# A change to a kernel

A Trainium2 kernel in Tile for eight cores. Each change is traced through the code before it is run; then its result is given, and at the end why.

## The inputs

From the reference program:

~~~python
kernel_name = 'mk_sandwich_d2_jaxref_r4_b7c72c'
~~~

The reference program's inputs, by name, type and shape, before any split over the cores:

~~~text
L0_attn_x: bfloat16 [8, 512, 512]
L0_ffn_factors: bfloat16 [8, 512, 512]
L0_ffn_bias: bfloat16 [512]
L1_attn_norm_scale: bfloat16 [512]
L1_attn_split_scale: bfloat16 [512]
L1_attn_Wq: bfloat16 [512, 512]
L1_attn_Wk: bfloat16 [128, 512]
L1_attn_Wv: bfloat16 [128, 512]
L1_attn_Wo: bfloat16 [512, 512]
L1_ffn_gate_w: bfloat16 [1408, 512]
L1_ffn_up_w: bfloat16 [1408, 512]
L1_ffn_down_w: bfloat16 [512, 1408]
L1_ffn_gate_s: bfloat16 [1408]
L1_ffn_up_s: bfloat16 [1408]
L1_ffn_down_s: bfloat16 [512]
~~~

## The kernel

This version passes the check below.

~~~python
from concourse import bass, mybir
from concourse.masks import make_identity
F32 = mybir.dt.float32
BF = mybir.dt.bfloat16
ACTF = mybir.ActivationFunctionType
OP = mybir.AluOpType
AX = mybir.AxisListType
ALL = ("core_a", "core_b", "hbm")
EPS = 1e-5
NT = 4
D = 512
def input_shard_spec():
    return {
        "L0_attn_x": (ALL, None, None),
        "L0_ffn_factors": (None, ALL, None),
        "L1_attn_Wq": (ALL, None),
        "L1_attn_Wk": (ALL, None),
        "L1_attn_Wv": (ALL, None),
        "L1_attn_Wo": (None, ALL),
        "L1_ffn_gate_w": (ALL, None),
        "L1_ffn_up_w": (ALL, None),
        "L1_ffn_down_w": (None, ALL),
        "L1_ffn_gate_s": (ALL,),
        "L1_ffn_up_s": (ALL,),
    }
def kernel(tc, ins, outs):
    nc = tc.nc
    V, S, G, T = nc.vector, nc.scalar, nc.gpsimd, nc.tensor
    RG = [list(range(8))]
    out = outs[0]
    ins = {k: v[tuple(slice(None) for _ in v.shape)] for k, v in ins.items()}
    sb_cm = tc.tile_pool(name="sb", bufs=1)
    ps_cm = tc.tile_pool(name="ps", bufs=1, space=bass.MemoryType.PSUM)
    with sb_cm as sb, ps_cm as ps:
        def acc(name):
            return ps.tile([128, 512], F32, name=name, tag="acc", bufs=6)
        def sc(name):
            return ps.tile([128, 512], F32, name=name, tag="sc", bufs=2)
        def tp(name):
            return ps.tile([128, 4, 128], BF, name=name, tag="acc", bufs=6)
        def ptile(name, shape, dt=F32, bufs=1, tag=None):
            return sb.tile(shape, dt, name=name, tag=tag or name, bufs=bufs)
        S.preload_act_table_set("natural_log_exp_and_others")
        xt = ptile("xt", [128, NT, D], BF)
        for t in range(NT):
            nc.sync.dma_start(out=xt[:, t, :], in_=ins["L0_attn_x"][0, t * 128:(t + 1) * 128, :])
        fac = ptile("fac", [128, 4, D], BF)
        for a in range(4):
            nc.sync.dma_start(out=fac[:, a, :], in_=ins["L0_ffn_factors"][2 * a:2 * a + 2].rearrange("b d e -> (b d) e"))
        vec = ptile("vec", [128, 128], BF)
        aw = ptile("aw", [128, D], BF)
        wo = ptile("wo", [128, 4, 64], BF)
        gn0 = ptile("gn0", [128, D], BF)
        gn1 = ptile("gn1", [128, D], BF)
        un0 = ptile("un0", [128, D], BF)
        un1 = ptile("un1", [128, D], BF)
        dn = ptile("dn", [128, 4, 176], BF)
        bb = ptile("bb", [128, D], BF)
        warm = ptile("warm", [128, D], BF)
        V.memset(warm[:], 0.0)
        ident = ptile("ident", [128, 128], BF)
        make_identity(nc, ident[:])
        epst = ptile("epst", [128, 1])
        V.memset(epst[:], EPS)
        avg = ptile("avg", [128, 128], BF)
        V.memset(avg[:], 1.0 / D)
        G.memset(vec[:], 0.0)
        nhalf = ptile("nhalf", [128, 1])
        G.memset(nhalf[:], -0.5)
        nc.sync.dma_start(out=vec[0:4, :], in_=ins["L1_attn_norm_scale"].rearrange("(a b) -> a b", b=128))
        nc.sync.dma_start(out=vec[4:8, :], in_=ins["L1_attn_split_scale"].rearrange("(a b) -> a b", b=128))
        nc.sync.dma_start(out=aw[0:64, :], in_=ins["L1_attn_Wq"][:, :])
        nc.sync.dma_start(out=aw[64:80, :], in_=ins["L1_attn_Wk"][:, :])
        nc.sync.dma_start(out=aw[80:96, :], in_=ins["L1_attn_Wv"][:, :])
        nc.sync.dma_start(out=vec[8:12, :], in_=ins["L1_ffn_down_s"].rearrange("(a b) -> a b", b=128))
        for i, nm in enumerate(("L1_ffn_gate_s", "L1_ffn_up_s")):
            nc.sync.dma_start(out=vec[12 + 2 * i:13 + 2 * i, :], in_=ins[nm][0:128].unsqueeze(0))
            nc.sync.dma_start(out=vec[13 + 2 * i:14 + 2 * i, 0:48], in_=ins[nm][128:176].unsqueeze(0))
        nc.sync.dma_start(out=bb[:], in_=ins["L0_ffn_bias"].unsqueeze(0).broadcast_to((128, D)))
        nc.sync.dma_start(out=wo[:], in_=ins["L1_attn_Wo"].rearrange("(b p) h -> p b h", p=128))
        nc.sync.dma_start(out=gn0[:], in_=ins["L1_ffn_gate_w"][0:128, :])
        nc.sync.dma_start(out=gn1[0:48, :], in_=ins["L1_ffn_gate_w"][128:176, :])
        nc.sync.dma_start(out=un0[:], in_=ins["L1_ffn_up_w"][0:128, :])
        nc.sync.dma_start(out=un1[0:48, :], in_=ins["L1_ffn_up_w"][128:176, :])
        nc.sync.dma_start(out=dn[:], in_=ins["L1_ffn_down_w"].rearrange("(b p) i -> p b i", p=128))
        F8 = ptile("F8", [128, 4, D], BF)
        A8 = ptile("A8", [128, 8, 4, 96], BF)
        WO8 = ptile("WO8", [128, 4, D], BF)
        GU8 = ptile("GU8", [128, 8, 4, 352], BF)
        D8 = ptile("D8", [128, 8, D], BF)
        DR8 = ptile("DR8", [128, 3, D], BF)
        OB = [ptile(f"OB{t}", [128, 8, D], BF) for t in range(NT)]
        coll = tc.collective(
            replica_groups=RG, sems=10,
            shared_outs=[F8[:], A8[:], WO8[:], GU8[:], D8[:], DR8[:]] + [o[:] for o in OB])
        cc = coll.__enter__()
        def bcast(dst, src, pat, k, sizes=None):
            inc = cc.remote_dma_broadcast_einops(dst, src, remote_sem=cc.sems[k], repeat=pat, sizes=sizes)
            cc.wait_inc(cc.sems[k], inc, acquire=[dst])
        def run(gens):
            live = [[t0, i, g] for i, (t0, g) in enumerate(gens)]
            while live:
                live.sort(key=lambda e: (e[0], e[1]))
                e = live[0]
                try:
                    e[0] += next(e[2])
                except StopIteration:
                    live.remove(e)
        def small(name, w=1, bufs=4):
            return sb.tile([128, w], F32, name=name, tag=name, bufs=bufs)
        def bn(src, name):
            st = sb.tile([128, 6], F32, name="st", tag="st", bufs=4)
            V.bn_stats(st[:], src)
            mv = small("mv_" + name, 2)
            V.bn_aggr(mv[:], st[:])
            return mv
        def pow_rstd(v, scale, name):
            a = small("pa_" + name)
            G.tensor_scalar(a[:], v, scale, EPS, OP.mult, OP.add)
            r = small("pr_" + name)
            G.tensor_tensor(r[:], a[:], nhalf[:], OP.pow)
            return r
        def act_pow(v, scale, bias, p, name):
            a = small("la_" + name)
            S.activation(a[:], v, ACTF.Ln, scale=scale, bias=bias)
            r = small("lr_" + name)
            S.activation(r[:], a[:], ACTF.Exp, scale=p)
            return r
        def center_evac(p, rows, dst, scale):
            tmp = sb.tile([128, D], BF, name="cev", tag="cev", bufs=2)
            sm = small("cevs")
            S.activation(tmp[0:rows, :], p[0:rows, :], ACTF.Copy, scale=scale, accum_out=sm[0:rows, :])
            mn = small("cevm")
            V.tensor_scalar(mn[0:rows, :], sm[0:rows, :], 1.0 / D, None, OP.mult)
            V.tensor_scalar(dst, tmp[0:rows, :], mn[0:rows, :], None, OP.subtract)
        def keep_warm(n, w=512):
            pz = sc("warmp")
            for _ in range(n):
                T.matmul(pz[:, 0:w], lhsT=warm[:, 0:128], rhs=warm[:, 0:w], start=True, stop=True)
        keep_warm(9)
        sel = ptile("sel", [128, 64], BF)
        h = ptile("h", [128, NT, D], BF)
        Sp = [acc(f"S{i}") for i in range(4)]
        hT = ptile("hT", [128, 4, 512], BF)
        m0, r0 = [], []
        def ln0(t):
            V.tensor_scalar(h[:, t, :], xt[:, t, :], m0[t][:, 0:1], r0[t][:], OP.subtract, OP.mult)
            for i in range(4):
                T.matmul(Sp[i][:], lhsT=h[:, t, i * 128:(i + 1) * 128], rhs=h[:, t, :], start=(t == 0), stop=(t == NT - 1))
        for t in range(NT):
            mv = bn(xt[:, t, :], "x")
            m0.append(mv)
            r0.append(act_pow(mv[:, 1:2], 1.0, epst[:], -0.5, "x"))
            if t == 0:
                V.tensor_tensor(sel[:], ident[:, 0:64], ident[:, 64:128], OP.add)
            if t >= 1:
                ln0(t - 1)
        pF = sc("pF")
        for a in range(4):
            T.matmul(pF[0:64, :], lhsT=sel[:], rhs=fac[:, a, :], start=(a == 0), stop=(a == 3))
        ln0(NT - 1)
        Fm = ptile("Fm", [64, D], BF)
        center_evac(pF, 64, Fm[:], 8.0 ** -0.5)
        bcast(F8[:], Fm[:], "R (k j) e -> S (R j) k e", 0, {"j": 16})
        vT = ptile("vT", [128, 16])
        nsT = ptile("nsT", [128, 4])
        Am0 = ptile("Am0", [128, 4, 96], BF)
        Am = ptile("Am", [128, 4, 96], BF)
        WT = ptile("WT", [128, 4, 512], BF)
        V1 = ptile("V1", [128, 4, 2, 65], BF)
        G.memset(V1[:, :, :, 64:65], 1.0)
        AQ = ptile("AQ", [128, 4, 4, 2, 64], BF)
        AK = ptile("AK", [128, 4, 8, 16], BF)
        def hTt(t, eng):
            p = tp("hTp")
            for j in range(4):
                T.transpose(p[:, j, :], h[:, t, j * 128:(j + 1) * 128], ident[:])
            (V.tensor_copy if eng == "v" else S.copy)(hT[:, :, t * 128:(t + 1) * 128], p[:])
        def gen_soft(i):
            nm = small("nmax")
            V.tensor_reduce(nm[:], Sp[i][:], axis=AX.X, op=OP.max, negate=True)
            yield 0.8
            P = sb.tile([128, D], BF, name="P", tag="P", bufs=3)
            Z = small("Z0")
            S.activation(P[:], Sp[i][:], ACTF.Exp, bias=nm[:], accum_out=Z[:])
            yield 0.8
            rz = small("rz0")
            V.reciprocal(rz[:], Z[:])
            dz = sb.tile([128, 128], BF, name="dz", tag="dz", bufs=3)
            V.tensor_scalar(dz[:], ident[:], rz[:], None, OP.mult)
            yield 0.4
            pw = sc("pw")
            for j in range(4):
                T.matmul(pw[:, j * 128:(j + 1) * 128], lhsT=P[:, j * 128:(j + 1) * 128], rhs=dz[:], start=True, stop=True)
            yield 0.6
            (S.copy if i % 2 == 0 else V.tensor_copy)(WT[:, :, i * 128:(i + 1) * 128], pw[:].rearrange("p (j c) -> p j c", j=4))
        def gen_hT():
            for t in range(NT):
                hTt(t, "v")
                yield 1.0
        def gen_A():
            vp = tp("vp")
            T.transpose(vp[:, 0, :], vec[:], ident[:])
            yield 0.4
            V.tensor_copy(vT[:], vp[:, 0, 0:16])
            V.tensor_tensor(nsT[:], vT[:, 0:4], vT[:, 4:8], OP.mult)
            pA = acc("pA")
            pAv = pA[:, 0:384].rearrange("p (k o) -> p k o", k=4)
            for k in range(4):
                T.matmul(pAv[:, k, :], lhsT=aw[0:96, k * 128:(k + 1) * 128], rhs=ident[0:96, 0:96], start=True, stop=True)
            yield 0.8
            V.tensor_tensor(Am0[:], pAv, nsT[:].unsqueeze(2).broadcast_to((128, 4, 96)), OP.mult)
            yield 0.8
            pC = acc("pC")
            for k in range(4):
                T.matmul(pC[:, 0:96], lhsT=avg[:], rhs=Am0[:, k, :], start=(k == 0), stop=(k == 3))
            yield 0.6
            V.tensor_tensor(Am[:], Am0[:], pC[:, 0:96].unsqueeze(1).broadcast_to((128, 4, 96)), OP.subtract)
            bcast(A8[:].rearrange("p r k o -> p r (k o)"), Am[:].rearrange("p k o -> p (k o)"), "R p f -> S p R f", 1)
            yield 0.1
        def gen_bias():
            bs = small("bs")
            S.activation(bb[:], bb[:], ACTF.Copy, accum_out=bs[:])
            bm = small("bm")
            G.tensor_scalar(bm[:], bs[:], 1.0 / D, None, OP.mult)
            G.tensor_scalar(bb[:], bb[:], bm[:], None, OP.subtract)
            yield 0.1
        def gen_AQ():
            for k in range(4):
                G.tensor_copy(AQ[:, k], A8[:, :, k, 0:64].rearrange("p (g m) o -> p m g o", g=2))
                G.tensor_copy(AK[:, k], A8[:, :, k, 64:80])
                yield 0.8
        run([(0, gen_hT()), (0.3, gen_A()), (6.0, gen_bias())] + [(1.15 * i, gen_soft(i)) for i in range(4)])
        def gen_wo():
            pW = sc("pW")
            for b in range(4):
                T.matmul(pW[0:64, b * 128:(b + 1) * 128], lhsT=wo[:, b, :], rhs=ident[:], start=True, stop=True)
            yield 0.6
            Wom = ptile("Wom", [64, D], BF)
            center_evac(pW, 64, Wom[:], 1.0)
            bcast(WO8[:], Wom[:], "R (k j) e -> S (R j) k e", 2, {"j": 16})
            yield 0.1
        GR = ptile("GR", [128, 4, 2, 3, 8, 16], BF)
        def gen_gu():
            dg = [ptile(f"dgg{i}", [128, 128], BF) for i in range(4)]
            for i in range(4):
                G.tensor_scalar(dg[i][:], ident[:], vT[:, 12 + i:13 + i], None, OP.mult)
            yield 1.0
            GUm = ptile("GUm", [128, 4, 352], BF)
            for k in range(4):
                pg = sc("pg")
                ks = slice(k * 128, (k + 1) * 128)
                T.matmul(pg[:, 0:128], lhsT=gn0[:, ks], rhs=dg[0][:], start=True, stop=True)
                T.matmul(pg[:, 176:304], lhsT=un0[:, ks], rhs=dg[2][:], start=True, stop=True)
                T.matmul(pg[:, 128:176], lhsT=gn1[0:48, ks], rhs=dg[1][0:48, 0:48], start=True, stop=True)
                T.matmul(pg[:, 304:352], lhsT=un1[0:48, ks], rhs=dg[3][0:48, 0:48], start=True, stop=True)
                yield 0.5
                S.copy(GUm[:, k, :], pg[:, 0:352])
                yield 0.7
            bcast(GU8[:].rearrange("p r k o -> p r (k o)"), GUm[:].rearrange("p k o -> p (k o)"), "R p f -> S p R f", 3)
            yield 0.1
        def gen_d():
            dd = [ptile(f"dds{i}", [128, 128], BF) for i in range(4)]
            for i in range(4):
                G.tensor_scalar(dd[i][:], ident[:], vT[:, 8 + i:9 + i], 0.5, OP.mult, OP.mult)
            yield 1.0
            Dm = ptile("Dm", [128, D], BF)
            Drm = ptile("Drm", [48, D], BF)
            for half, (rows, dst) in enumerate(((128, Dm), (48, Drm))):
                pd = sc("pd")
                for b in range(4):
                    T.matmul(pd[0:rows, b * 128:(b + 1) * 128], lhsT=dn[:, b, half * 128:half * 128 + rows], rhs=dd[b][:], start=True, stop=True)
                yield 0.5
                center_evac(pd, rows, dst[:], 1.0)
                yield 0.7
            bcast(D8[:], Dm[:], "R p f -> S p R f", 4)
            bcast(DR8[:], Drm[:], "R (k j) e -> S (R j) k e", 5, {"j": 16})
            yield 0.1
        def gen_gr():
            for k in range(4):
                for u in range(2):
                    c0 = u * 176 + 128
                    G.tensor_copy(GR[:, k, u], GU8[:, :, k, c0:c0 + 48].rearrange("p r (j c) -> p j r c", j=3))
                    yield 0.5
        x1 = ptile("x1", [128, NT, D], BF)
        x2 = ptile("x2", [128, NT, D], BF)
        hin = ptile("hin", [128, NT, D], BF)
        h2T = ptile("h2T", [128, 4, 512], BF)
        qT = ptile("qT", [128, 4, 512], BF)
        kT = ptile("kT", [128, 512], BF)
        negM, s1 = [None] * NT, [None] * NT
        def ssq(src, bias, name):
            j = sb.tile([128, D], BF, name="junk", tag="junk", bufs=3)
            q = small("ssq_" + name)
            if bias is None:
                S.activation(j[:], src, ACTF.Square, accum_out=q[:])
            else:
                S.activation(j[:], src, ACTF.Square, bias=bias, accum_out=q[:])
            return q
        def transpose4(dst, views, eng):
            p = tp("trp")
            for k in range(4):
                T.transpose(p[:, k, :], views[k], ident[:])
            if eng == "v":
                V.tensor_copy(dst, p[:])
            else:
                S.copy(dst, p[:])
        def perm(ap):
            return ap.rearrange("p (k r j) -> p r k j", k=4, j=16)
        def unperm(ap):
            return ap.rearrange("p (r k j) -> p r k j", k=4, j=16)
        def phase_a(t):
            ts = slice(t * 128, (t + 1) * 128)
            pc = acc("ctx")
            for j in range(4):
                T.matmul(pc[:], lhsT=hT[:, j, ts], rhs=WT[:, j, :], start=(j == 0), stop=(j == 3))
            yield 1.2
            mv = bn(pc[:], "c")
            yield 0.8
            r = act_pow(mv[:, 1:2], 1.0, epst[:], -0.5, "c")
            yield 0.7
            V.scalar_tensor_tensor(x1[:, t, :], pc[:], r[:], xt[:, t, :], OP.mult, OP.add)
            sh = ptile(f"sh{t}", [128, 1])
            G.tensor_scalar(sh[:], mv[:, 0:1], r[:], -1.0, OP.mult, OP.mult)
            nM = ptile(f"nM{t}", [128, 1])
            G.tensor_tensor(nM[:], sh[:], m0[t][:, 0:1], OP.subtract)
            s1[t] = sh
            negM[t] = nM
            yield 0.8
            q1 = ssq(x1[:, t, :], nM[:], "x1")
            h1T = sb.tile([128, 4, 128], BF, name="h1T", tag="h1T", bufs=2)
            h1 = sb.tile([128, D], BF, name="h1", tag="h1", bufs=2)
            V.tensor_scalar(perm(h1[:]), unperm(x1[:, t, :]), nM[:], None, OP.add)
            yield 0.4
            transpose4(h1T[:], [h1[:, k * 128:(k + 1) * 128] for k in range(4)], "v")
            yield 0.9
            sd = act_pow(q1[:], 1.0 / D, epst[:], 0.5, "s")
            e1 = small("e1")
            G.tensor_scalar(e1[:], q1[:], EPS / D, EPS * EPS, OP.mult, OP.add)
            pf = acc("ffn0")
            for k in range(4):
                T.matmul(pf[:], lhsT=h1T[:, k, :], rhs=F8[:, k, :], start=(k == 0), stop=False)
            yield 0.4
            dv = sb.tile([128, 128], BF, name="dv", tag="dv", bufs=2)
            V.tensor_scalar(dv[:], ident[:], sd[:], None, OP.mult)
            T.matmul(pf[:], lhsT=dv[:], rhs=bb[:], start=False, stop=True)
            yield 0.9
            q = ssq(pf[:], None, "f")
            r = act_pow(q[:], 1.0 / D, e1[:], -0.5, "f")
            yield 1.4
            V.scalar_tensor_tensor(x2[:, t, :], pf[:], r[:], x1[:, t, :], OP.mult, OP.add)
            yield 0.8
            q = ssq(x2[:, t, :], nM[:], "x2")
            ln = small("ln", 2)
            S.activation(ln[:, 0:1], q[:], ACTF.Ln, scale=1.0 / D)
            S.activation(ln[:, 1:2], q[:], ACTF.Ln, scale=1.0 / D, bias=epst[:])
            su = small("su", 2)
            S.activation(su[:], ln[:], ACTF.Exp, scale=0.5)
            yield 1.4
            dn2 = small("dn2", 2)
            V.scalar_tensor_tensor(dn2[:, 0:1], su[:, 1:2], 1e-8, su[:, 0:1], OP.mult, OP.add)
            rc = small("rc", 2)
            V.reciprocal(rc[:, 0:1], dn2[:, 0:1])
            h2 = sb.tile([128, D], BF, name="h2", tag="h2", bufs=2)
            V.tensor_scalar(h2[:], x2[:, t, :], rc[:, 0:1], None, OP.mult)
            S.activation(rc[:, 1:2], ln[:, 1:2], ACTF.Exp, scale=-0.5)
            G.tensor_scalar(hin[:, t, :], x2[:, t, :], nM[:], rc[:, 1:2], OP.add, OP.mult)
            yield 0.6
            transpose4(h2T[:, :, ts], [h2[:, k * 128:(k + 1) * 128] for k in range(4)], "v")
            yield 0.8
            pk = sc("pk")
            for k in range(4):
                T.matmul(pk[:, 0:128], lhsT=AK[:, k].rearrange("p r o -> p (r o)"), rhs=h2T[:, k, ts], start=(k == 0), stop=(k == 3))
            for k in range(4):
                T.matmul(pk[:, 128:256], lhsT=h2T[:, k, ts], rhs=A8[:, :, k, 80:96], start=(k == 0), stop=(k == 3))
            pq = sc("pq")
            for m in range(4):
                for k in range(4):
                    T.matmul(pq[:, m * 128:(m + 1) * 128], lhsT=AQ[:, k, m].rearrange("p g o -> p (g o)"), rhs=h2T[:, k, ts], start=(k == 0), stop=(k == 3))
            yield 0.7
            S.copy(kT[:, ts], pk[:, 0:128])
            S.copy(V1[:, t, :, 0:64], pk[:, 128:256].rearrange("p (g d) -> p g d", g=2))
            yield 0.8
            S.copy(qT[:, :, ts], pq[:].rearrange("p (m s) -> p m s", m=4))
        run([(4.2 * t, phase_a(t)) for t in range(NT)] + [(0.5, gen_AQ()), (1.0, gen_wo()), (3.0, gen_gu()), (9.0, gen_d()), (16.0, gen_gr())])
        def phase_b(s):
            ss = slice(s * 128, (s + 1) * 128)
            po = [acc(f"po{g}") for g in range(2)]
            prev = None
            def av(m, P2):
                for g in range(2):
                    for tb in range(4):
                        T.matmul(po[g][:, m * 65:(m + 1) * 65], lhsT=P2[g][:, tb, :], rhs=V1[:, tb, g, :], start=(tb == 0), stop=(tb == 3))
            for m in range(4):
                P2 = []
                pp = [sc("sT"), sc("sT")]
                for tb in range(4):
                    for g in range(2):
                        lo = g * 64
                        T.matmul(pp[g][:, tb * 128:(tb + 1) * 128], lhsT=kT[lo:lo + 64, tb * 128:(tb + 1) * 128], rhs=qT[lo:lo + 64, m, ss], start=True, stop=True)
                for g in range(2):
                    pe = sb.tile([128, 4, 128], BF, name="pe", tag="pe", bufs=4)
                    S.activation(pe[:], pp[g][:].rearrange("p (a b) -> p a b", a=4), ACTF.Exp, scale=0.125)
                    P2.append(pe)
                if prev is not None:
                    av(m - 1, prev)
                prev = P2
                yield 1.2
            av(3, prev)
            yield 0.5
            on = sb.tile([128, D], BF, name="on", tag="on", bufs=2)
            for g in range(2):
                pov = po[g][:, 0:260].rearrange("p (m d) -> p m d", m=4)
                rz = small("rz1", 4)
                V.reciprocal(rz[:], pov[:, :, 64])
                V.tensor_tensor(on[:].rearrange("p (k r j) -> p r k j", k=4, j=16)[:, g * 4:(g + 1) * 4], pov[:, :, 0:64].rearrange("p m (k j) -> p m k j", j=16), rz[:].unsqueeze(2).unsqueeze(3).broadcast_to((128, 4, 4, 16)), OP.mult)
            onv = on[:].rearrange("p (k c) -> p k c", k=4)
            yield 1.2
            oT = sb.tile([128, 4, 128], BF, name="oT", tag="oT", bufs=2)
            transpose4(oT[:], [onv[:, k] for k in range(4)], "v")
            yield 0.8
            py = acc("py")
            T.matmul(py[:], lhsT=ident[:], rhs=hin[:, s, :], start=True, stop=False)
            for k in range(4):
                T.matmul(py[:], lhsT=oT[:, k, :], rhs=WO8[:, k, :], start=False, stop=(k == 3))
            yield 1.4
            q = ssq(py[:], None, "y")
            r = pow_rstd(q[:], 1.0 / D, "y")
            yield 1.6
            x3 = sb.tile([128, D], BF, name="x3", tag="x3", bufs=2)
            V.scalar_tensor_tensor(x3[:], py[:], r[:], x2[:, s, :], OP.mult, OP.add)
            yield 0.8
            q = ssq(x3[:], negM[s][:], "x3")
            r = pow_rstd(q[:], 1.0 / D, "x3")
            yield 1.6
            z = sb.tile([128, D], BF, name="z", tag="z", bufs=2)
            V.tensor_scalar(z[:], x3[:], negM[s][:], r[:], OP.add, OP.mult)
            x3s = sb.tile([128, D], BF, name="x3s", tag="x3s", bufs=2)
            G.tensor_scalar(x3s[:], x3[:], s1[s][:], None, OP.add)
            yield 0.4
            zT = sb.tile([128, 4, 128], BF, name="zT", tag="zT", bufs=2)
            transpose4(zT[:], [z[:, k * 128:(k + 1) * 128] for k in range(4)], "v")
            yield 0.8
            hd = sb.tile([128, 11, 128], BF, name="hd", tag="hd", bufs=2)
            for n0, n1 in ((0, 4), (4, 8), (8, 11)):
                w = (n1 - n0) * 128
                pgu = [acc("pgate"), acc("pup")]
                for u in range(2):
                    for n in range(n0, n1):
                        for k in range(4):
                            if n < 8:
                                lw = GU8[:, n, k, u * 176:u * 176 + 128]
                            else:
                                lw = GR[:, k, u, n - 8].rearrange("p r c -> p (r c)")
                            T.matmul(pgu[u][:, (n - n0) * 128:(n - n0 + 1) * 128], lhsT=lw, rhs=zT[:, k, :], start=(k == 0), stop=(k == 3))
                    yield 0.3 * (n1 - n0)
                th = sb.tile([128, 512], BF, name="th", tag="th", bufs=2)
                S.activation(th[:, 0:w], pgu[0][:, 0:w], ACTF.Tanh, scale=0.5)
                a = sb.tile([128, 512], BF, name="a", tag="a", bufs=2)
                V.scalar_tensor_tensor(a[:, 0:w], th[:, 0:w], 1.0, pgu[1][:, 0:w], OP.add, OP.mult)
                V.tensor_tensor(hd[:, n0:n1, :], pgu[0][:, 0:w].rearrange("p (n s) -> p n s", s=128), a[:, 0:w].rearrange("p (n s) -> p n s", s=128), OP.mult)
                yield 0.01
            yield 1.0
            pz = acc("pz")
            for n in range(11):
                T.matmul(pz[:], lhsT=hd[:, n, :], rhs=(D8[:, n, :] if n < 8 else DR8[:, n - 8, :]), start=(n == 0), stop=(n == 10))
            yield 3.0
            q = ssq(pz[:], None, "z")
            r = pow_rstd(q[:], 1.0 / D, "z")
            yield 1.6
            ob = sb.tile([128, D], BF, name="ob", tag="ob", bufs=2)
            V.scalar_tensor_tensor(ob[:], pz[:], r[:], x3s[:], OP.mult, OP.add)
            yield 0.8
            bcast(OB[s][:], ob[:], "R p f -> S p R f", 6 + s)
            nc.sync.dma_start(out=out[:, ss, :].rearrange("r p f -> p r f"), in_=OB[s][:])
        run([(0, phase_b(0)), (5, phase_b(1)), (16, phase_b(2)), (28, phase_b(3))])
        coll.__exit__(None, None, None)
~~~

## The check

Each version is built for the chip and then run in the instruction-level simulator with its race detector on. The run must end, and the outputs must be finite and agree with the reference within bounds. A version can fail by a data race, a semaphore race, a deadlock, NaN or inf, wrong values, a read of memory that it has not written, or a refusal by the build. The simulator fills memory that was never written with NaN and refuses most reads of bytes that still belong to an earlier tile. Tile gives a tile its slot at its first write; tiles of one tag take their slots in the order in which the code first writes them, while other ready work may be reordered; a deadlock over slots is found when the kernel is built. The race detector takes semaphore waits and drains, with what follows from them, as order. Queue order serves between TensorE's matmuls and transposes, except in the row-tile case below; on another engine it does not order a compute instruction's write after an earlier compute instruction's read, whatever the distance. It also counts as data races, when nothing orders them, two engines on one PSUM bank and 32-partition quadrant, reads included; two matmuls from different row tiles of one tiling mode into one bank and quadrant; and two Pool instructions in which different Q7 cores both read or both write the same 16 partitions, the cores being counted from each operand's start partition. A wait on an engine's compute instruction covers its earlier compute instructions. Most reads of SBUF or PSUM bytes last written under another tensor's name are refused, padding included.

## Change 1, to the kernel above

~~~diff
--- before.py
+++ after.py
@@ -155,13 +155,16 @@
                 V.tensor_tensor(sel[:], ident[:, 0:64], ident[:, 64:128], OP.add)
             if t >= 1:
                 ln0(t - 1)
-        pF = sc("pF")
-        for a in range(4):
-            T.matmul(pF[0:64, :], lhsT=sel[:], rhs=fac[:, a, :], start=(a == 0), stop=(a == 3))
         ln0(NT - 1)
-        Fm = ptile("Fm", [64, D], BF)
-        center_evac(pF, 64, Fm[:], 8.0 ** -0.5)
-        bcast(F8[:], Fm[:], "R (k j) e -> S (R j) k e", 0, {"j": 16})
+        def gen_F():
+            pF = sc("pF")
+            for a in range(4):
+                T.matmul(pF[0:64, :], lhsT=sel[:], rhs=fac[:, a, :], start=(a == 0), stop=(a == 3))
+            yield 1.0
+            Fm = ptile("Fm", [64, D], BF)
+            center_evac(pF, 64, Fm[:], 8.0 ** -0.5)
+            bcast(F8[:], Fm[:], "R (k j) e -> S (R j) k e", 0, {"j": 16})
+            yield 0.1
         vT = ptile("vT", [128, 16])
         nsT = ptile("nsT", [128, 4])
         Am0 = ptile("Am0", [128, 4, 96], BF)
@@ -180,13 +183,13 @@
             nm = small("nmax")
             V.tensor_reduce(nm[:], Sp[i][:], axis=AX.X, op=OP.max, negate=True)
             yield 0.8
-            P = sb.tile([128, D], BF, name="P", tag="P", bufs=3)
+            P = sb.tile([128, D], BF, name="P", tag="P", bufs=4)
             Z = small("Z0")
             S.activation(P[:], Sp[i][:], ACTF.Exp, bias=nm[:], accum_out=Z[:])
             yield 0.8
             rz = small("rz0")
             V.reciprocal(rz[:], Z[:])
-            dz = sb.tile([128, 128], BF, name="dz", tag="dz", bufs=3)
+            dz = sb.tile([128, 128], BF, name="dz", tag="dz", bufs=4)
             V.tensor_scalar(dz[:], ident[:], rz[:], None, OP.mult)
             yield 0.4
             pw = sc("pw")
@@ -230,7 +233,10 @@
                 G.tensor_copy(AQ[:, k], A8[:, :, k, 0:64].rearrange("p (g m) o -> p m g o", g=2))
                 G.tensor_copy(AK[:, k], A8[:, :, k, 64:80])
                 yield 0.8
-        run([(0, gen_hT()), (0.3, gen_A()), (6.0, gen_bias())] + [(1.15 * i, gen_soft(i)) for i in range(4)])
+        for i in range(4):
+            for _ in gen_soft(i):
+                pass
+        run([(0, gen_F()), (0.4, gen_hT()), (1.0, gen_A()), (6.0, gen_bias())])
         def gen_wo():
             pW = sc("pW")
             for b in range(4):
@@ -319,11 +325,11 @@
             yield 0.8
             r = act_pow(mv[:, 1:2], 1.0, epst[:], -0.5, "c")
             yield 0.7
+            sh = ptile(f"sh{t}", [128, 1])
+            V.tensor_scalar(sh[:], mv[:, 0:1], r[:], -1.0, OP.mult, OP.mult)
+            nM = ptile(f"nM{t}", [128, 1])
+            V.tensor_tensor(nM[:], sh[:], m0[t][:, 0:1], OP.subtract)
             V.scalar_tensor_tensor(x1[:, t, :], pc[:], r[:], xt[:, t, :], OP.mult, OP.add)
-            sh = ptile(f"sh{t}", [128, 1])
-            G.tensor_scalar(sh[:], mv[:, 0:1], r[:], -1.0, OP.mult, OP.mult)
-            nM = ptile(f"nM{t}", [128, 1])
-            G.tensor_tensor(nM[:], sh[:], m0[t][:, 0:1], OP.subtract)
             s1[t] = sh
             negM[t] = nM
             yield 0.8
@@ -382,7 +388,7 @@
             S.copy(V1[:, t, :, 0:64], pk[:, 128:256].rearrange("p (g d) -> p g d", g=2))
             yield 0.8
             S.copy(qT[:, :, ts], pq[:].rearrange("p (m s) -> p m s", m=4))
-        run([(4.2 * t, phase_a(t)) for t in range(NT)] + [(0.5, gen_AQ()), (1.0, gen_wo()), (3.0, gen_gu()), (9.0, gen_d()), (16.0, gen_gr())])
+        run([(3.0 * t, phase_a(t)) for t in range(NT)] + [(30.0, gen_AQ()), (31.0, gen_wo()), (33.0, gen_gu()), (39.0, gen_d()), (46.0, gen_gr())])
         def phase_b(s):
             ss = slice(s * 128, (s + 1) * 128)
             po = [acc(f"po{g}") for g in range(2)]
~~~

### Trace

1. Hunks in order.
 - Hunk 1 moves the `pF` matmuls, `center_evac` and the `F8` broadcast into a generator `gen_F`; `ln0(NT - 1)` now precedes them. It touches PSUM tag "sc", tiles `Fm` and `F8`, and `cc.sems[0]`.
 - Hunk 2 raises `P` and `dz` from 3 to 4 buffers.
 - Hunk 3 drains the four `gen_soft(i)` one after another, then runs `gen_F`, `gen_hT`, `gen_A` and `gen_bias`. It touches "sc", "acc", `WT`, `hT`, `vT`, `Am` and `A8`.
 - Hunk 4 moves `sh` and `nM` from Pool to Vector, ahead of the `x1` write.
 - Hunk 5 changes start times: `phase_a(t)` from 4.2·t to 3.0·t, `gen_AQ` from 0.5 to 30.0, `gen_wo` from 1.0 to 31.0, `gen_gu` from 3.0 to 33.0, `gen_d` from 9.0 to 39.0, `gen_gr` from 16.0 to 46.0. It touches `AQ`, `AK`, `WO8`, `GU8`, `D8`, `DR8` and `GR`.

2. Hunk 1: does anything read `F8` before the code of `gen_F` has written it? `run` picks the lowest time; `gen_F` starts at 0, is resumed at 1.0 and issues `bcast(F8[:], Fm[:], ...)` there. The first reader is `rhs=F8[:, k, :]` in `phase_a`, in the later `run`, which starts only after the first `run` has emptied its list. At 1.0 `gen_F` (index 0) sorts ahead of `gen_A` (index 2), so broadcast 0 is still coded before broadcast 1. Each keeps its own semaphore, `cc.sems[0]` and `cc.sems[1]`, and `cc.wait_inc(..., acquire=[dst])` follows each. The inputs `sel` and `fac` are written before this point: `sel` at t == 0 of the loop, `fac` by the four loads. The move holds.

3. Hunk 2: extra space is one `P` slot of 512 × 2 = 1024 bytes and one `dz` slot of 128 × 2 = 256 bytes per partition. Growth of 1280 bytes is small against the usable space per partition; no sum is formed. With four softmax trips each trip simply has its own slot.

4. Hunk 3, PSUM slots. "sc" has two slots. The order of first writes is `warmp`, then `pw` four times, then `pF`. `pw` for i=2 needs the release of an earlier `pw`, whose last reader is the copy into `WT` of its own drained generator, coded earlier. For `pF` the last two `pw` copies are likewise earlier code. "acc" has six slots and `Sp` holds four. Each `Sp[i]` is last read by the `S.activation(P[:], Sp[i][:], ...)`, now coded before any `hTp`, `vp`, `pA` or `pC`. Every reuse therefore waits on earlier code, and no cycle forms here.

5. Hunk 3, data. All of `Sp` must be finished before `gen_soft(0)`: `ln0(3)`, with `stop=(t == NT - 1)`, is coded above. `WT` is filled column block by column block for i=0..3 before `phase_a`. `hT` is filled by `gen_hT` at 0.4, 1.4, 2.4 and 3.4. `vT` is written in `gen_A` at 1.4, and `A8` is broadcast at 1.0+0.4+0.8+0.8+0.6 = 3.6. `bb` is centred at 6.0. All of these finish by the end of the first `run`.

6. Hunk 4: are the operands legal on Vector, and written? `mv[:, 0:1]`, `r[:]` and `m0[t]` are SBUF fp32 [128,1] columns, all written earlier by `bn_aggr` and the Scalar activation. Two pointer-like scalars are not mixed: `r[:]` is the one pointer scalar and -1.0 is an immediate. All start at partition 0, so the Trainium skill's VectorE page, on inputs that start in different quadrants, raises no hang. Same-engine dependencies through `sh` and `nM` carry Tile's semaphores. `x1` no longer precedes them, and neither reads `x1`. No fault.

7. Hunk 5, the times. In `phase_a(t)` the yields before the `pk` block are 1.2, 0.8, 0.7, 0.8, 0.4, 0.9, 0.4, 0.9, 1.4, 0.8, 1.4, 0.6 and 0.8. The running sums are 1.2, 2.0, 2.7, 3.5, 3.9, 4.8, 5.2, 6.1, 7.5, 8.3, 9.7, 10.3 and 11.1. So `phase_a(0)` resumes into `pk = sc("pk")` at 11.1, `phase_a(1)` at 14.1, `phase_a(2)` at 17.1 and `phase_a(3)` at 20.1. The last one ends at 20.1 + 0.7 + 0.8 = 21.6.

8. Which code writes what this block reads? The lines are `lhsT=AK[:, k].rearrange("p r o -> p (r o)")` and `lhsT=AQ[:, k, m].rearrange("p g o -> p (g o)")`. The only writers of those tiles are in `gen_AQ`: `G.tensor_copy(AQ[:, k], ...)` and `G.tensor_copy(AK[:, k], ...)`. Before the change they were issued at 0.5, 1.3, 2.1 and 2.9, well ahead of 11.1. Now the first is at 30.0 and the last at 32.4.

9. Could the scheduler lift those writes ahead of the reads? `run` is plain Python: `live.sort` takes the smallest time, and `next(e[2])` emits that generator's instructions at once. The list reaches 30.0 only after all `phase_a` entries, the latest at 21.6, have been removed. In traced order all sixteen K matmuls and all sixty-four Q matmuls read `AK` and `AQ` before any write exists. Dependencies follow traced order, so the later Pool copies would be ordered as writes after those reads, not as their producers. Nothing earlier writes these bytes under these names: `ptile("AQ", ...)` and `ptile("AK", ...)` only declare them, and no memset touches them. `V1[:, :, :, 64:65]` is the only tile nearby that gets a memset.

10. What does the first such read meet? `AK[:, 0]` has no write, and a tile takes its slot at its first write, so the matmul into `pk[:, 0:128]` asks for bytes that this kernel has not produced. If the bytes are reached at run time they are NaN filler. Either way the fault is a read of unwritten memory. The shape is the same for t = 0, 1, 2 and 3, and no schedule avoids it. A NaN in `kT` and the outputs would come only afterwards.

11. Remaining places, briefly. `WO8` is read in `phase_b`, in the next `run`, after `gen_wo` at 31.0 and its broadcast at 31.6. `gen_gu` at 33.0 reads `vT`, already written, and its `GU8` broadcast comes at 33.0 + 1.0 + 4·1.2 = 38.8. `gen_gr` first reads `GU8` at 46.0, after that. `gen_d` at 39.0 broadcasts `D8` and `DR8` before `phase_b`. The spacing of 3.0 between `phase_a` chains puts more of them in flight over "h1T", "dv" and "h2", each with two slots, but every reuse follows the coded last read of the earlier holder. These close.

12. Weighing. The one certain fault is that the K and Q projections of `phase_a` read `AK` and `AQ` some nineteen time units before the only code that writes them, on every schedule. A report as a slot cycle at build, or as NaN, is a possible other face of the same fault. The forecast is a read of memory never written, met first at the `AK` matmul of `phase_a(0)`.

Verdict before the run: it reads memory that it has not written, or goes out of bounds (chance of passing: 2 in 100).

### Result

The version read memory that it had not written, or went out of bounds.

~~~text
concourse.bass_interp.WorkerFailure: Worker process crashed during simulation: 1 (exit code 1), 2 (exit code 1), 3 (exit code 1), 4 (exit code 1), 5 (exit code 1), 6 (exit code 1), 7 (exit code 1), 8 (exit code 1)
Worker 1 raised RuntimeError: Attempt to read data for sbuf tensor AK_242 (id: 58) accessed memory that's uninitialized
(The other workers' errors are in this exception's `raised`, and on stderr.)
~~~

## Trying a fix

Steps 8 to 10 found it: the uninitialized sbuf tensor AK_242 (id: 58), reported by Worker 1, is the AK that the K matmul of phase_a(0) reads at 11.1. Its only writer, gen_AQ, enters at 30.0. All four copies to AK and AQ must be coded before 11.1.

~~~diff
--- before.py
+++ after.py
@@ -389,5 +389,5 @@
             yield 0.8
             S.copy(qT[:, :, ts], pq[:].rearrange("p (m s) -> p m s", m=4))
-        run([(3.0 * t, phase_a(t)) for t in range(NT)] + [(30.0, gen_AQ()), (31.0, gen_wo()), (33.0, gen_gu()), (39.0, gen_d()), (46.0, gen_gr())])
+        run([(3.0 * t, phase_a(t)) for t in range(NT)] + [(6.5, gen_AQ()), (31.0, gen_wo()), (33.0, gen_gu()), (39.0, gen_d()), (46.0, gen_gr())])
         def phase_b(s):
             ss = slice(s * 128, (s + 1) * 128)
~~~

With gen_AQ at 6.5 its copies are coded at 6.5, 7.3, 8.1 and 8.9, before the first pk block at 11.1, and A8 is already broadcast. No tile or slot is added. WO8, GU8, D8, DR8 and GR have readers only in phase_b, so their late starts hold. The 3.0 spacing was built already, but nothing after the AK read has been simulated, so a hidden race remains the main risk. Chance of passing: 90 in 100.

The patched version passed the check.

The run confirms that emitting `gen_AQ` ahead of the first `pk` block cures the fault; the patched version was not run on a chip. It gives up only the late start of `gen_AQ`. "WO8, GU8, D8, DR8 and GR have readers only in phase_b" is false for `GU8`: `gen_gr` reads it at 46.0, after its broadcast at 38.8. "All four copies" are eight, two at each of four times. No run tested the other hunks alone.

## Why change 1 failed

The rule comes from the code: `run` is a Python merge that sorts by `(e[0], e[1])` and emits a generator's instructions at `next(e[2])`, and Tile derives dependencies from that order. Before the change, `(0.5, gen_AQ())` put the producers first. The same instruction order on a chip would feed the matmuls whatever bytes lay there, so it would be harmed too; not run there.

The trace in hindsight. Steps 8 and 9 decided it, and both hold. One number is too wide: step 12 says the projections read "some nineteen time units before the only code that writes them"; 18.9 holds for `phase_a(0)` alone, and the gaps for the other three are 15.9, 12.9 and 9.9. The result settles the doubt left in steps 10 and 12: the build accepted the program, and the simulator refused the read, with neither a slot cycle nor NaN reported. The patched version passed with the remaining late starts and the 3.0 spacing in place, so the check found no second fault there.

To carry over. When start times in a Python-interleaved schedule are moved, add up the yields to each read and check that the generator that writes the tile is emitted before the first reader, because dependencies follow the traced order.
